# A change to a kernel

A Trainium2 kernel in raw Bass. Each change is traced through the code before it is run; then its result is given, and at the end why.

## The inputs

From the reference program:

~~~python
kernel_name = 'mk_adaln_ffn_d1_seqx_r8_534d3f'
~~~

The reference program's inputs, by name, type and shape:

~~~text
x: float32 [128, 32, 512]
cond_512: float32 [128, 64]
L0_cond_weights: float32 [4, 32, 32, 3]
L0_cond_biases: float32 [4, 32]
L0_cond_mod_w: float32 [4, 32, 64]
L0_cond_mod_b: float32 [4, 32]
L0_ffn_gate_w: float32 [16, 512]
L0_ffn_bias: float32 [16]
L0_ffn_Wg: float32 [16, 256, 512]
L0_ffn_Wu: float32 [16, 256, 512]
L0_ffn_Wd: float32 [16, 512, 256]
L0_ffn_Sg: float32 [256, 512]
L0_ffn_Su: float32 [256, 512]
L0_ffn_Sd: float32 [512, 256]
~~~

## The kernel

This version passes the check below. Parts that the changes do not touch are left out, as marked.

~~~python
from contextlib import ExitStack
import concourse.bass as bass
from concourse import mybir
P = 128
F32 = mybir.dt.float32
F32R = mybir.dt.float32r
BF16 = mybir.dt.bfloat16
I32 = mybir.dt.int32
U32 = mybir.dt.uint32
ALU = mybir.AluOpType
ACT = mybir.ActivationFunctionType
AX_X = mybir.AxisListType.X
def mk_adaln_ffn(nc, x, style, cw, cb, mod_w, mod_b, gate_w, ebias, Wg, Wu, Wd, Sg, Su, Sd, out):
    B, C, L = x.shape
    NL, _, _, K = cw.shape
    SD = style.shape[1]
    E, I, H = Wg.shape
    TOPK = 4
    T = B * C
    G = T // P
    NB = P // C
    HC = H // P
# ... lines 23 to 25 left out
    assert 2 * MAXJOBS == T // P
    COLS = T // P
    PAD = 2 * P
# ... lines 29 to 34 stand in the diff
    WBANK = (2, 3, 6, 7, 0, 1)
    BK = (1 / 8, 3 / 8, 3 / 8, 1 / 8)
    UPK = tuple(2 * b for b in BK)
    x_rows = x.rearrange("b c l -> (b c) l")
    h_rows = nc.dram_tensor("h_rows", [T + PAD, H], F32, kind="Internal").ap()
    lists = nc.dram_tensor("lists", [P * E * COLS, 2], F32, kind="Internal").ap()
    with ExitStack() as ctx:
        def sb(name, shape, dt=F32):
            return ctx.enter_context(nc.sbuf_tensor(name, shape, dt))
        def sem(name):
            return ctx.enter_context(nc.semaphore(name))
        bank = [ctx.enter_context(nc.psum_tensor(f"bank{i}", [P, 512], F32)) for i in range(8)]
        ident = sb("ident", [P, P])
        tri = sb("tri", [P, P], BF16)
        ones = sb("ones", [P, P], BF16)
# ... lines 50 to 53 left out
        tok = sb("tok", [P, 1])
        tok_i = sb("tok_i", [P, 1], I32)
        pad_i = sb("pad_i", [P, 2], I32)
# ... lines 57 to 64 stand in the diff
        sty = sb("sty", [P, SD])
# ... lines 66 to 83 stand in the diff
        wup = [[sb(f"wup{b}_{x}", [P, HC, 2 * I], F32R) for x in ("hi", "lo")] for b in range(2)]
        wdn = [[sb(f"wdn{b}_{x}", [P, IC, H], F32R) for x in ("hi", "lo")] for b in range(2)]
# ... lines 86 to 98 stand in the diff
        z = sb("z", [P, 2, I])
        zt = [sb("zt_hi", [P, 2, IC, P], F32R), sb("zt_lo", [P, 2, IC, P], F32R)]
        logit = sb("logit", [P, E])
# ... lines 102 to 124 left out
        before = sb("before", [P, E + 1, E])
# ... lines 126 to 132 left out
        first = sb("first", [P, E + 1])
        beyond = sb("beyond", [P, E + 1])
        table = sb("table", [P, E + 1, 5], I32)
# ... lines 136 to 142 stand in the diff
        sid_next = sb("sid_next", [P, 1], I32)
        xg = sb("xg", [P, 2, H])
        yb = sb("yb", [P, 2, H])
        names = ("setup_loaded iota_done consts_done dve_step mats_ready modt_ready modt_copied "
                 "s_psum diag_t wts_hi wts_lo dem_psum sqrt_done scales_ready gate_t "
# ... lines 148 to 154 stand in the diff
                 "gather_id b_gathered0 b_gathered1 b_xt_t b_xt_hi b_xt_lo b_up b_sg b_z b_zt_t b_zt_hi b_zt_lo "
                 "b_down b_y scatter_id b_added0 b_added1 landed_pool landed_act landed_dve landed_pe landed_sp").split()
        S = {n: sem(n) for n in names}
# ... lines 158 to 160 left out
        def products(pe, hi, lo, hi_wait=None, lo_wait=None):
            for passes, wait in ((hi, hi_wait), (lo, lo_wait)):
                if wait is not None:
                    pe.wait_ge(*wait)
                for dst, a, b, start, stop in passes:
                    r = pe.matmul(dst, a, b, start=start, stop=stop)
            return r
        def in_passes(dst, fixed, data, fixed_first, first, last):
            order = (lambda f, x: (f, x)) if fixed_first else (lambda f, x: (x, f))
            hi = [(dst,) + order(f[a], x[0]) for f, x in zip(fixed, data) for a in range(2)]
            lo = [(dst,) + order(f[0], x[1]) for f, x in zip(fixed, data)]
            hi = [p + (first and n == 0, False) for n, p in enumerate(hi)]
            lo = [p + (False, last and n == len(lo) - 1) for n, p in enumerate(lo)]
            return hi, lo
# ... lines 175 to 177 left out
        def routed(eng, expert):
# ... lines 179 to 181 left out
            with eng.Fori(0, turns) as p:
                for u in range(2):
                    i = p * 2 + u
                    def one():
                        first = eng.value_load(table[0:1, bass.ds(i, 1), 2], min_val=0, max_val=JOBS)
                        end = eng.value_load(table[0:1, bass.ds(i, 1), 3], min_val=1, max_val=JOBS)
                        expert(i, first, end, 1 - u)
                    if u == 0:
                        one()
# ... lines 191 to 196 stand in the diff
            for l in range(NL):
                for b in range(NB):
                    sp.dma_start(wnat[C * b:C * b + C, l].rearrange("o i k -> o (i k)"),
                                 cw[l].rearrange("o i k -> o (i k)")).then_inc(S["setup_loaded"], 16)
            for b in range(NB):
                sp.dma_start(modb[C * b:C * b + C, :], mod_b.rearrange("l c -> c l"), allow_slow_non_contiguous=True).then_inc(S["setup_loaded"], 16)
                sp.dma_start(cbias[C * b:C * b + C, :], cb.rearrange("l c -> c l"), allow_slow_non_contiguous=True).then_inc(S["setup_loaded"], 16)
            sp.dma_start(modw[:], mod_w.rearrange("l c d -> (l c) d")).then_inc(S["setup_loaded"], 16)
            sp.dma_start(sty[:], style).then_inc(S["setup_loaded"], 16)
            sp.dma_start(gnat[:], gate_w).then_inc(S["setup_loaded"], 16)
            sp.dma_start(biasrow[:], ebias.rearrange("(a e) -> a e", a=1).broadcast_to([P, E])).then_inc(S["setup_loaded"], 16)
            sp.dma_start(wraw[:, 0:IC, :], Sg.rearrange("(m p) h -> p m h", p=P)).then_inc(S["raw_loaded"], 16)
            sp.dma_start(wraw[:, IC:, :], Su.rearrange("(m p) h -> p m h", p=P)).then_inc(S["raw_loaded"], 16)
            sp.dma_start(wdraw[:], Sd.rearrange("(m p) i -> p m i", p=P)).then_inc(S["raw_loaded"], 16)
            for g in range(2):
                sp.dma_start(xraw[:, g, :], x_rows[P * g:P * g + P, :]).then_inc(S[f"x_loaded{g}"], 16)
                sp.dma_start(xbase[:, g, :], x_rows[P * g:P * g + P, :]).then_inc(S[f"base_loaded{g}"], 16)
# ... lines 214 to 228 stand in the diff
                    if tail < 1:
                        sp.dma_start(xbase[:, 1 - par, :], x_rows[bass.ds(P * (g + 1), P), :]).then_inc(S[f"base_loaded{1 - par}"], 16)
            body(0, 0, 0, head=True)
# ... lines 232 to 238 left out
            sp.dma_start(xbase[:, 1, :], x_rows[P * (G - 1):P * G, :]).then_inc(S["base_loaded1"], 16)
            body(G - 1, 1, None, tail=1)
            body(G, 0, None, tail=2)
            sp.wait_ge(S["scattered0"], 16 * TOPK * (G // 2))
            sp.wait_ge(S["scattered1"], 16 * TOPK * (G // 2))
            sp.dma_start(all_lists[:], lists.rearrange("(p n) w -> p n w", p=P)).then_inc(S["lists_loaded"], 16)
            def load_expert(i):
                number = sp.value_load(table[0:1, bass.ds(i, 1), 0], min_val=0, max_val=E - 1)
                sp.dma_start(wraw[:, 0:IC, :], Wg[bass.ds(number, 1)].rearrange("a (m p) h -> p (a m) h", p=P)).then_inc(S["raw_loaded"], 16)
                sp.dma_start(wraw[:, IC:, :], Wu[bass.ds(number, 1)].rearrange("a (m p) h -> p (a m) h", p=P)).then_inc(S["raw_loaded"], 16)
                sp.dma_start(wdraw[:], Wd[bass.ds(number, 1)].rearrange("a (m p) i -> p (a m) i", p=P)).then_inc(S["raw_loaded"], 16)
            sp.wait_ge(S["w_t"], HC + IC)
            sp.wait_ge(S["table_ready"], 1)
# ... lines 252 to 259 left out
        def _(pool):
# ... lines 261 to 264 left out
            pool.memset(ident[:], 0.0).then_inc(S["iota_done"], 1)
            pool.memset(tri[:], 1.0).then_inc(S["iota_done"], 1)
            pool.memset(ones[:], 1.0).then_inc(S["iota_done"], 1)
# ... lines 268 to 272 left out
            pool.wait_ge(S["fill_written"], 16 * (PAD // P + 1))
# ... lines 274 to 276 left out
            def scatter(g, par):
                pool.wait_ge(S["place_ready"], g + 1)
                land(pool)
                for k in range(TOPK):
                    pool.indirect_dma_start(
                        out=lists, out_offset=bass.IndirectOffsetOnAxis(ap=place[:, par, k:k + 1], axis=0),
                        in_=entry[:, par, k, :], in_offset=None).then_inc(S[f"scattered{par}"], 16)
            with pool.Fori(0, G // 2) as it:
                for u in range(2):
# ... lines 286 to 293 stand in the diff
                pool.indirect_dma_start(out=xg[:, u, :], out_offset=None, in_=h_rows,
                                        in_offset=bass.IndirectOffsetOnAxis(ap=gid[:, u, :], axis=0)).then_inc(S[f"b_gathered{u}"], 16)
            start = column(0)
            for u in range(2):
                pool.tensor_copy(gid[:, u, :], all_ids[:, bass.ds(start + u, 1)]).then_inc(S["gather_id"], 1)
# ... lines 299 to 303 left out
            def add(u):
                pool.indirect_dma_start(out=out, out_offset=bass.IndirectOffsetOnAxis(ap=sid[:, u, :], axis=0),
                                        in_=yb[:, u, :], in_offset=None, compute_op=ALU.add).then_inc(S[f"b_added{u}"], 16)
# ... lines 307 to 314 left out
            def job(j, here, ahead):
                for u in range(2):
                    pool.wait_ge(S[f"b_gathered{u}"], 16 * (j + 1))
                    land(pool)
                    pool.tensor_copy(gid[:, u, :], all_ids[:, bass.ds(ahead + u, 1)]).then_inc(S["gather_id"], 1)
# ... lines 320 to 336 left out
            with pool.Fori(0, experts) as i:
                here, ahead = column(i), column(i + 1)
                first = pool.value_load(table[0:1, bass.ds(i, 1), 2], min_val=0, max_val=JOBS)
                last = pool.value_load(table[0:1, bass.ds(i, 1), 4], min_val=0, max_val=JOBS - 1)
                with pool.If(first < last):
                    with pool.Fori(first, last) as j:
                        at = in_lists((j - first) * 2 + here, 0, E * COLS - 4)
# ... lines 344 to 352 left out
        def _(act):
            def weights_hi(n, b, c):
                dst = wup[b][0][:, c, :] if c < HC else wdn[b][0][:, c - HC, :]
                act.wait_ge(S["w_t"], n * (HC + IC) + (c + 1))
# ... lines 357 to 392 stand in the diff
                if tail < 1:
                    act.wait_ge(S["l0_done"], g + 1)
                    first_in(g + 1, 1 - par, k[1])
                if tail < 2:
                    for ph in range(2):
                        act.wait_ge(S["l1_done"], g * 2 + (ph + 1))
# ... lines 399 to 417 stand in the diff
                        act.wait_ge(S["z_ready"], g - 1)
                    act.activation(sg[:, 0, :], bank[6][:, 0:I], ACT.Sigmoid).then_inc(S["sg_ready"], 1)
                if stage:
                    act.wait_ge(S["zt_t"], g)
                    act.activation(zt[0][:, 0].rearrange("p c t -> p (c t)"), bank[7][:, 0:I], ACT.Copy).then_inc(S["zt_hi"], 1)
# ... lines 423 to 432 stand in the diff
                        act.wait_ge(S["mask_ready"], g - 1)
                    act.activation(sig[:], logit[:], ACT.Sigmoid).then_inc(S["sig_ready"], 1)
            act.wait_ge(S["scales_ready"], 1)
# ... lines 436 to 445 left out
            def turned_in(j, u):
                act.wait_ge(S["b_xt_t"], j * 2 + (u + 1))
                act.activation(xt[0][:, u].rearrange("p c t -> p (c t)"), bank[4 + u][:], ACT.Copy).then_inc(S["b_xt_hi"], 1)
# ... lines 449 to 452 left out
            def job(j, ahead, b):
# ... lines 454 to 459 left out
                def z_in(u):
                    act.wait_ge(S["b_zt_t"], j * 2 + (u + 1))
                    act.activation(zt[0][:, u].rearrange("p c t -> p (c t)"), bank[2 + u][:, 0:I], ACT.Copy).then_inc(S["b_zt_hi"], 1)
# ... lines 463 to 480 left out
        def _(dve):
            count = [0]
            def link(ins):
                ins.then_inc(S["dve_step"], 1)
                count[0] += 1
                dve.wait_ge(S["dve_step"], count[0])
# ... lines 487 to 502 stand in the diff
            dve.tensor_scalar(region[:], iota_e[:], float(T), None, ALU.mult)
            link(dve.tensor_scalar(thresh[:], iota_e[:], float(JOB), None, ALU.mult))
            link(dve.tensor_copy(iota_bf[:], iota_b[:]))
# ... lines 506 to 508 left out
            dve.wait_ge(S["setup_loaded"], 16 * (NL * NB + 2 * NB + 4))
# ... lines 510 to 517 left out
            for n in range(K):
                for at, l, terms in plans:
                    if n < len(terms):
# ... lines 521 to 523 left out
                        else:
                            r = dve.scalar_tensor_tensor(out=mats[:, at, :], in0=w(l, k), scalar=c, in1=mats[:, at, :],
                                                         op0=ALU.mult, op1=ALU.add)
                link(r)
# ... lines 528 to 547 stand in the diff
            link(dve.reciprocal(d[:].rearrange("p l g -> p (l g)"), dv[:].rearrange("p l g -> p (l g)")))
            stt = dve.scalar_tensor_tensor
            stt(out=cA[:, 0, :], in0=d[:, 0, :], scalar=SCALE, in1=d[:, 1, :], op0=ALU.mult, op1=ALU.mult)
            stt(out=cA[:, 1, :], in0=s[:, 1, :], scalar=SCALE, in1=s[:, 2, :], op0=ALU.mult, op1=ALU.mult)
            stt(out=cA[:, 2, :], in0=d[:, 2, :], scalar=SCALE, in1=s[:, 3, :], op0=ALU.mult, op1=ALU.mult)
            dve.tensor_scalar(cA[:, 3, :], d[:, 3, :], SCALE, None, ALU.mult)
# ... lines 554 to 567 stand in the diff
                dst = wup[b][1][:, c, :] if c < HC else wdn[b][1][:, c - HC, :]
                hi = wup[b][0][:, c, :] if c < HC else wdn[b][0][:, c - HC, :]
                dve.wait_ge(S["w_hi"], n * (HC + IC) + (c + 1))
                dve.tensor_tensor(dst, bank[WBANK[c]][:], hi.bitcast(F32), ALU.subtract).then_inc(S["w_lo"], 1)
# ... lines 572 to 575 left out
            def step(ins):
                base[1] += 1
                ins.then_inc(S["dve_step"], 1)
                dve.wait_ge(S["dve_step"], base[0] + base[1] if base[2] is None else base[2] + base[1])
            def split(hi, lo, src, ready):
                ins = dve.tensor_copy(hi, src)
                ins.then_inc(ready, 1)
# ... lines 583 to 593 stand in the diff
                if tail < 1:
                    first_in(g + 1, 1 - par, None)
# ... lines 596 to 608 stand in the diff
                    step(dve.tensor_tensor(pos[:], bank[7][:, 0:E], region[:], ALU.add))
                    step(dve.tensor_tensor(hotpos[:], hot[:], pos[:].rearrange("p (a e) -> p a e", a=1).broadcast_to([P, TOPK, E]), ALU.mult))
# ... lines 611 to 614 left out
                    land(dve)
                    dve.tensor_tensor(place[:, par, :], lane_i[:], col_i[:], ALU.add).then_inc(S["place_ready"], 1)
# ... lines 617 to 625 stand in the diff
                    dve.tensor_tensor(z[:, 0, :], z[:, 0, :], bank[6][:, I:2 * I], ALU.mult).then_inc(S["z_ready"], 1)
                    dve.wait_ge(S["zt_hi"], g)
                    dve.tensor_tensor(zt[1][:, 0].rearrange("p c t -> p (c t)"), bank[7][:, 0:I],
                                      zt[0][:, 0].rearrange("p c t -> p (c t)").bitcast(F32), ALU.subtract).then_inc(S["zt_lo"], 1)
                    dve.wait_ge(S["logits_done"], g)
                    step(dve.tensor_copy(lpart[:], bank[0][:, E:2 * E]))
                    dve.tensor_tensor(logit[:], bank[0][:, 0:E], lpart[:], ALU.add).then_inc(S["logit_ready"], 1)
# ... lines 633 to 645 left out
                    if not (early and g < 3):
                        dve.wait_ge(S[f"scattered{1 - par}"], k * (16 * TOPK))
# ... lines 648 to 651 left out
                    dve.wait_ge(S[f"base_loaded{1 - par}"], (k + 1) * 16)
                    if not (early and g < 3):
                        dve.wait_ge(S[f"o_written{1 - par}"], k * 16)
                    dve.tensor_tensor(orow[:, 1 - par, :], xbase[:, 1 - par, :], bank[5][:], ALU.add).then_inc(S["o_ready"], 1)
            assert P * E * COLS == P << 9 and COLS * P == T and P == 1 << 7
            first_in(0, 0, None)
            layer0(0)
# ... lines 659 to 665 stand in the diff
                assert base[1] == per_group, base[1]
                body(it * 2 + 4, 0, it + 1)
# ... lines 668 to 673 left out
            rows = lambda a: a.rearrange("p (a e) -> p a e", a=1).broadcast_to([P, E + 1, E])
# ... lines 675 to 718 left out
                    dve.tensor_tensor(z[:, u, :], sg[:, u, :], bank[u][:, 0:I], ALU.mult).then_inc(S["dve_step"], 1)
# ... lines 720 to 742 left out
            def expert(i, first, end, b):
                at = dve.value_load(table[0:1, bass.ds(i, 1), 1], min_val=0, max_val=(E - 1) * COLS)
# ... lines 745 to 751 left out
        def _(pe):
            pe.wait_ge(S["setup_loaded"], 16 * (NL * NB + 2 * NB + 4))
            pe.wait_ge(S["iota_done"], 9)
            pe.transpose(bank[6][0:SD, 0:P], modw[:], ident[:])
            pe.transpose(bank[6][0:SD, P:2 * P], sty[:], ident[:]).then_inc(S["modt_ready"], 1)
            pe.wait_ge(S["modt_copied"], 1)
            for l in range(NL):
# ... lines 759 to 784 stand in the diff
            def expert_passes(u, x, w, chunks, dst):
                return in_passes(dst, [[w[a][:, c, :] for a in range(2)] for c in range(chunks)],
# ... lines 787 to 795 left out
            def layer0(g):
                if isinstance(g, int) and g == 0:
                    pe.wait_ge(S["w_lo"], HC + IC)
                else:
# ... lines 800 to 810 stand in the diff
                if tail < 2:
                    if stage:
# ... lines 813 to 862 stand in the diff
                    elif not (early and g == 1):
                        pe.wait_ge(S["logit_ready"], g - 1)
# ... lines 865 to 871 left out
                    products(pe, *down(0, 0, bank[5][:]), (S["zt_hi"], g), (S["zt_lo"], g)).then_inc(S["down_done"], 1)
# ... lines 873 to 884 left out
            pe.matmul(bank[7][:, 0:E], ones[:], cum[:, G % 2, :], start=True, stop=True).then_inc(S["count_done"], 1)
# ... lines 886 to 937 left out
def kernel(**inputs):
# ... lines 939 to 948 left out
    B, C, L = inputs["x"].shape
# ... lines 950 to 953 left out
~~~

## The check

Each version is built for the chip and then run in the instruction-level simulator with its race detector on. The run must end, and the outputs must be finite and agree with the reference within bounds. A version can fail by a data race, a semaphore race, a deadlock, NaN or inf, wrong values, a read of memory that it has not written, or a refusal by the build. The simulator fills memory that was never written with NaN and refuses most reads of bytes that still belong to an earlier tile.

## Change 1, to the kernel above

~~~diff
--- before.py
+++ after.py
@@ -29,6 +29,10 @@
     TAPS = (3, 6, 3, 6)
     TAP0 = (0, 3, 9, 12)
     NT = sum(TAPS)
+    UP, SAME, DOWN, SQ = K, K + 1, K + 3, K + 7
+    NM = K + 7
+    Q = P // C
+    W = 2 * L // Q
     SCALE = 1.0 / float(C * K * K) ** 0.5
     assert L == 512 and H == L and C * NB == P and 2 * I == 512 and NL == 4 and K == 3
     JOBS = TOPK * T // JOB + E
@@ -57,8 +61,8 @@
         wnat = sb("wnat", [P, NL, C, K])
         mats = sb("mats", [P, NT + 4, C])
         wsq = sb("wsq", [P, NL, C, K])
-        diag = sb("diag", [P, NT + 4, NB, C])
-        cwt = [sb("cwt_hi", [P, NT, P], F32R), sb("cwt_lo", [P, NT, P], F32R)]
+        big = sb("big", [P, NM + 4, Q, C])
+        cwt = [sb("cwt_hi", [P, NM, P], F32R), sb("cwt_lo", [P, NM, P], F32R)]
         wsqt = sb("wsqt", [P, NL, P])
         modw = sb("modw", [P, SD])
         modwt = sb("modwt", [SD, NL, NB, C])
@@ -66,18 +70,19 @@
         styt = sb("styt", [SD, B])
         modb = sb("modb", [P, NL])
         cbias = sb("cbias", [P, NL])
-        s = sb("s", [P, NL, G])
-        s2 = sb("s2", [P, NL, G])
-        dv = sb("dv", [P, NL, G])
-        d = sb("d", [P, NL, G])
-        cA = sb("cA", [P, NL, G])
-        cB = sb("cB", [P, NL, G])
-        edge = sb("edge", [P, G])
+        s = sb("s", [P, NL, B])
+        s2 = sb("s2", [P, NL, B])
+        dv = sb("dv", [P, NL, B])
+        d = sb("d", [P, NL, B])
+        cA = sb("cA", [P, NL, B])
+        cB = sb("cB", [P, NL, B])
+        edge = sb("edge", [P, B])
+        own = sb("own", [P, 3, G])
         epsb = sb("epsb", [P, 1])
         biasrow = sb("biasrow", [P, E])
         gnat = sb("gnat", [E, H])
         gwt = sb("gwt", [P, HC, 2, E], F32R)
-        listinit = sb("listinit", [P, E * COLS, 2])
+        all_lists = sb("all_lists", [P, E * COLS, 2])
         zrow = sb("zrow", [P, H])
         wraw = sb("wraw", [P, 2 * IC, H])
         wdraw = sb("wdraw", [P, HC, I])
@@ -86,13 +91,14 @@
         xraw = sb("xraw", [P, 2, L])
         xbase = sb("xbase", [P, 2, L])
         x0 = [sb("x0_hi", [P, L + 2], F32R), sb("x0_lo", [P, L + 2], F32R)]
-        x1 = [sb("x1_hi", [P, L + 2], F32R), sb("x1_lo", [P, L + 2], F32R)]
-        x2 = [sb("x2_hi", [P, 2, L + 2], F32R), sb("x2_lo", [P, 2, L + 2], F32R)]
-        x3 = [sb("x3_hi", [P, 2, L + 2], F32R), sb("x3_lo", [P, 2, L + 2], F32R)]
-        t1 = sb("t1", [P, L])
-        t2 = sb("t2", [P, 2, L])
-        t3 = sb("t3", [P, 2, L])
-        hrow = sb("hrow", [P, 2, L])
+        x1p = sb("x1p", [P, 2, 2, L // 2], F32R)
+        x1 = sb("x1", [P, 2, NB, W], F32R)
+        x2 = [sb("x2_hi", [P, NB, W + 1], F32R), sb("x2_lo", [P, NB, W + 1], F32R)]
+        x3 = [sb("x3_hi", [P, NB, W + 2], F32R), sb("x3_lo", [P, NB, W + 2], F32R)]
+        t1 = sb("t1", [P, 2, L // 2])
+        t2 = sb("t2", [P, NB, W])
+        t3 = sb("t3", [P, NB, W + 1])
+        hrow = sb("hrow", [P, 2, NB, L // Q])
         orow = sb("orow", [P, 2, L])
         xt = [sb("xt_hi", [P, 2, HC, P], F32R), sb("xt_lo", [P, 2, HC, P], F32R)]
         sg = sb("sg", [P, 2, I])
@@ -136,7 +142,6 @@
         ahalf = sb("ahalf", [P, E // 2])
         pairs = sb("pairs", [P, 1])
         meta = sb("meta", [P, 3], I32)
-        all_lists = sb("all_lists", [P, E * COLS, 2])
         all_ids = sb("all_ids", [P, E * COLS], I32)
         gid = sb("gid", [P, 2, 1], I32)
         sid = sb("sid", [P, 2, 1], I32)
@@ -148,7 +153,7 @@
                  "raw_loaded w_t w_hi w_lo pads_zero fill_written "
                  "x_loaded0 x_loaded1 base_loaded0 base_loaded1 x0_hi x0_lo "
                  "l0_done l1_done l2_done l3_done t1_ready t2_ready t3_ready h_ready "
-                 "x1_ready x2_ready x3_ready xt_t xt_hi xt_lo up_done sg_ready z_ready "
+                 "x1_ready x1_stacked x2_ready x3_ready xt_t xt_hi xt_lo up_done sg_ready z_ready "
                  "logits_done sig_ready mask_ready prefix_done place_ready zt_t zt_hi zt_lo down_done "
                  "o_ready h_written0 h_written1 o_written0 o_written1 scattered0 scattered1 "
                  "lists_loaded count_done table_ready ids_ready logit_ready "
@@ -191,6 +196,9 @@
                     else:
                         with eng.If(i < experts):
                             one()
+        MATRICES = ((0, 0, K), (1, SAME, 2), (2, DOWN, 4), (None, UP, 1))
+        def of_matrices(src, at, m):
+            return big[:, at:at + m].rearrange("p t q c -> p (t q c)") if src is None else bank[src][:, 0:m * P]
         block = ctx.enter_context(nc.Block())
         @block.sync
         def _(sp):
@@ -214,15 +222,28 @@
             sp.wait_ge(S["consts_done"], 1)
             for n in range(PAD // P):
                 sp.dma_start(h_rows[T + P * n:T + P * n + P, :], zrow[:]).then_inc(S["fill_written"], 16)
-            sp.dma_start(lists.rearrange("(p n) w -> p n w", p=P), listinit[:]).then_inc(S["fill_written"], 16)
+            sp.dma_start(lists.rearrange("(p n) w -> p n w", p=P), all_lists[:]).then_inc(S["fill_written"], 16)
+            def stack(g):
+                sp.wait_ge(S["x1_ready"], g * 2 + 2)
+                if not (isinstance(g, int) and g == 0):
+                    sp.wait_ge(S["l1_done"], g * 2)
+                for q, (plane, src, dst) in enumerate(((1, 0, 1), (0, 0, 0), (1, 0, 0), (0, 1, 0))):
+                    n = W - src - dst
+                    for b in range(NB):
+                        sp.dma_start(x1[C * q:C * q + C, :, b, dst:dst + n].bitcast(F32),
+                                     x1p[C * b:C * b + C, :, plane, src:src + n].bitcast(F32)).then_inc(S["x1_stacked"], 16)
+            stack(0)
             def body(g, par, k, head=False, tail=0):
                 if tail < 2:
                     if tail < 1:
                         sp.wait_ge(S["x0_hi"], g + 1)
                         sp.wait_ge(S["x0_lo"], g + 1)
                         sp.dma_start(xraw[:, par, :], x_rows[bass.ds(P * (g + 2), P), :]).then_inc(S[f"x_loaded{par}"], 16)
+                        stack(g + 1)
                     sp.wait_ge(S["h_ready"], g + 1)
-                    sp.dma_start(h_rows[bass.ds(P * g, P), :], hrow[:, par, :]).then_inc(S[f"h_written{par}"], 16)
+                    for q in range(Q):
+                        sp.dma_start(h_rows[bass.ds(P * g, P), q * (L // Q):(q + 1) * (L // Q)].rearrange("(b c) w -> c b w", b=NB),
+                                     hrow[C * q:C * q + C, par]).then_inc(S[f"h_written{par}"], 16)
                 if not head:
                     sp.wait_ge(S["o_ready"], g)
                     sp.dma_start(out[bass.ds(P * (g - 1), P), :], orow[:, 1 - par, :]).then_inc(S[f"o_written{1 - par}"], 16)
@@ -286,8 +307,8 @@
                     scatter(it * 2 + u, u)
             pool.wait_ge(S["table_ready"], 1)
             pool.wait_ge(S["ids_ready"], 1)
-            pool.wait_ge(S["h_written0"], 16 * (G // 2))
-            pool.wait_ge(S["h_written1"], 16 * (G // 2))
+            pool.wait_ge(S["h_written0"], 16 * Q * (G // 2))
+            pool.wait_ge(S["h_written1"], 16 * Q * (G // 2))
             def column(i):
                 return pool.value_load(table[0:1, bass.ds(i, 1), 1], min_val=0, max_val=(E - 1) * COLS)
             def gather(u):
@@ -357,36 +378,33 @@
                 act.activation(dst, bank[WBANK[c]][:], ACT.Copy).then_inc(S["w_hi"], 1)
             act.wait_ge(S["dem_psum"], 1)
             act.wait_ge(S["consts_done"], 1)
-            act.activation(dv[:].rearrange("p l g -> p (l g)"), bank[5][:, 0:NL * G], ACT.Sqrt,
+            act.activation(dv[:].rearrange("p l g -> p (l g)"), bank[4][:, 0:NL * B], ACT.Sqrt,
                            scale=SCALE * SCALE, bias=epsb[:]).then_inc(S["sqrt_done"], 1)
-            for n in range(3):
-                act.wait_ge(S["diag_t"], n + 1)
-                dst = cwt[0][:, (0, 9, 12)[n]:(3, 12, 18)[n], :].rearrange("p t m -> p (t m)")
-                if n < 2:
-                    act.activation(dst, bank[n][:, 0:3 * P], ACT.Copy).then_inc(S["wts_hi"], 1)
-                else:
-                    act.activation(cwt[0][:, 12:15, :].rearrange("p t m -> p (t m)"), bank[2][:, 0:3 * P], ACT.Copy).then_inc(S["wts_hi"], 1)
-                    act.activation(cwt[0][:, 15:18, :].rearrange("p t m -> p (t m)"), bank[3][:, 0:3 * P], ACT.Copy).then_inc(S["wts_hi"], 1)
-            act.wait_ge(S["mats_ready"], 2)
-            act.activation(cwt[0][:, 3:9, :].rearrange("p t m -> p (t m)"),
-                           diag[:, 3:9].rearrange("p t b c -> p (t b c)"), ACT.Copy).then_inc(S["wts_hi"], 1)
+            for n, (src, at, m) in enumerate(MATRICES):
+                act.wait_ge(S["diag_t"], n + 1) if src is not None else act.wait_ge(S["mats_ready"], 2)
+                act.activation(cwt[0][:, at:at + m, :].rearrange("p t m -> p (t m)"), of_matrices(src, at, m),
+                               ACT.Copy).then_inc(S["wts_hi"], 1)
             act.wait_ge(S["gate_t"], 1)
             act.activation(gwt[:, :, 0, :], bank[6][:, 0:HC * E].rearrange("p (c e) -> p c e", c=HC), ACT.Copy).then_inc(S["wts_hi"], 1)
-            act.wait_ge(S["wts_hi"], 6)
+            act.wait_ge(S["wts_hi"], len(MATRICES) + 1)
             for c in range(HC + IC):
                 weights_hi(0, 0, c)
             def first_in(g, par, k):
                 act.wait_ge(S[f"x_loaded{par}"], 16 * (k + 1))
                 land(act)
-                act.activation(x0[0][:, 1:L + 1], xraw[:, par, :], ACT.Copy, scale=s[:, 0, bass.ds(g, 1)]).then_inc(S["x0_hi"], 1)
-            def evac(g, src, dst, l, done):
-                act.activation(dst, src, ACT.Identity, scale=cA[:, l, bass.ds(g, 1)], bias=cB[:, l, bass.ds(g, 1)]).then_inc(done, 1)
+                act.activation(x0[0][:, 1:L + 1], xraw[:, par, :], ACT.Copy, scale=own[:, 0, bass.ds(g, 1)]).then_inc(S["x0_hi"], 1)
+            def evac(g, samples, src, dst, l, done):
+                for n, b in enumerate(samples):
+                    r = act.activation(dst[:, n], src[:, n], ACT.Identity, scale=cA[:, l, bass.ds(g * NB + b, 1)],
+                                       bias=cB[:, l, bass.ds(g * NB + b, 1)])
+                r.then_inc(done, 1)
             def layer0(g):
                 act.wait_ge(S["l0_done"], g + 1)
                 if not (isinstance(g, int) and g == 0):
                     act.wait_ge(S["x1_ready"], g * 2)
                 land(act)
-                evac(g, bank[0][:], t1[:], 0, S["t1_ready"])
+                act.activation(t1[:], bank[0][:].rearrange("p (w two) -> p two w", two=2), ACT.Identity,
+                               scale=own[:, 1, bass.ds(g, 1)], bias=own[:, 2, bass.ds(g, 1)]).then_inc(S["t1_ready"], 1)
             def body(g, par, k, tail=0):
                 early = isinstance(g, int)
                 stage = not (early and g == 0)
@@ -399,19 +417,22 @@
                         if stage:
                             act.wait_ge(S["x2_ready"], g * 4 - 2 + 2 * ph)
                         land(act)
-                        evac(g, bank[1 + ph][:], t2[:, ph, :], 1, S["t2_ready"])
+                        evac(g, (2 * ph, 2 * ph + 1), bank[1 + ph][:].rearrange("p (b w) -> p b w", b=2),
+                             t2[:, 2 * ph:2 * ph + 2, :], 1, S["t2_ready"])
                 if stage:
                     act.wait_ge(S["xt_t"], g)
-                    act.activation(xt[0][:, 0].rearrange("p c t -> p (c t)"), bank[5][:], ACT.Copy).then_inc(S["xt_hi"], 1)
+                    act.activation(xt[0][:, 0].rearrange("p q (b c) -> p q b c", b=NB),
+                                   bank[5][:].rearrange("p (b q c) -> p q b c", b=NB, q=Q), ACT.Copy).then_inc(S["xt_hi"], 1)
+                if tail < 1:
+                    layer0(g + 1)
                 if tail < 2:
                     for ph in range(2):
                         act.wait_ge(S["l2_done"], g * 2 + (ph + 1))
                         if stage:
                             act.wait_ge(S["x3_ready"], g * 4 - 2 + 2 * ph)
                         land(act)
-                        evac(g, bank[3 + ph][:], t3[:, ph, :], 2, S["t3_ready"])
-                if tail < 1:
-                    layer0(g + 1)
+                        evac(g, (2 * ph, 2 * ph + 1), bank[3 + ph][:].rearrange("p (b w) -> p b w", b=2),
+                             t3[:, 2 * ph:2 * ph + 2, 1:W + 1], 2, S["t3_ready"])
                 if stage:
                     act.wait_ge(S["up_done"], g)
                     if not (early and g == 1):
@@ -423,10 +444,10 @@
                 if tail < 2:
                     act.wait_ge(S["l3_done"], g + 1)
                     if not (early and g < 2):
-                        act.wait_ge(S[f"h_written{par}"], k[0] * 16)
+                        act.wait_ge(S[f"h_written{par}"], k[0] * (16 * Q))
                         act.wait_ge(S["xt_t"], g - 1)
                     land(act)
-                    evac(g, bank[1][:], hrow[:, par, :], 3, S["h_ready"])
+                    evac(g, range(NB), bank[1][:].rearrange("p (b w) -> p b w", b=NB), hrow[:, par], 3, S["h_ready"])
                 if stage:
                     act.wait_ge(S["logit_ready"], g)
                     if not (early and g == 1):
@@ -487,16 +508,17 @@
             flat = lambda a: a.rearrange("p l i k -> p (l i) k")
             dve.memset(zrow[:], 0.0)
             dve.memset(epsb[:], 1e-8)
-            dve.memset(diag[:].rearrange("p t b c -> p (t b c)"), 0.0)
+            dve.memset(big[:].rearrange("p t b c -> p (t b c)"), 0.0)
             for a in range(2):
-                for t in (x0[a], x1[a]):
-                    dve.memset(t[:, 0:L + 2:L + 1].bitcast(F32), 0.0)
-                for t in (x2[a], x3[a]):
-                    dve.memset(t[:, :, 0:L + 2:L + 1].bitcast(F32), 0.0)
+                dve.memset(x0[a][:, 0:L + 2:L + 1].bitcast(F32), 0.0)
+                dve.memset(x1[:, a, :, 0:W:W - 1].bitcast(F32), 0.0)
+                dve.memset(x2[a][:, :, W:W + 1].bitcast(F32), 0.0)
+                dve.memset(x3[a][:, :, W + 1:W + 2].bitcast(F32), 0.0)
+            dve.memset(t3[:, :, 0:1], 0.0)
             link(dve.memset(cum[:].rearrange("p a e -> p (a e)"), 0.0))
             dve.wait_ge(S["iota_done"], 9)
-            link(dve.memset(listinit[:].rearrange("p n w -> p (n w)"), 0.0))
-            dve.tensor_copy(listinit[:, :, 0].rearrange("p (n a) -> p n a", a=2),
+            link(dve.memset(all_lists[:].rearrange("p n w -> p (n w)"), 0.0))
+            dve.tensor_copy(all_lists[:, :, 0].rearrange("p (n a) -> p n a", a=2),
                             pad_i[:].rearrange("p (n a) -> p n a", n=1).broadcast_to([P, E * COLS // 2, 2]))
             link(dve.tensor_copy(iota_e[:], iota_ei[:]))
             dve.tensor_copy(tok[:], tok_i[:])
@@ -528,20 +550,26 @@
             link(dve.tensor_tensor(wsq[:].rearrange("p l i k -> p (l i k)"), wnat[:].rearrange("p l i k -> p (l i k)"),
                                    wnat[:].rearrange("p l i k -> p (l i k)"), ALU.mult))
             link(dve.reduce_sum(mats[:, NT:NT + 4, :].rearrange("p l i -> p (l i)"), flat(wsq[:]), AX_X))
-            for b in range(NB):
-                r = dve.tensor_copy(diag[C * b:C * b + C, :, b, :], mats[C * b:C * b + C])
+            for q in range(Q):
+                rows = slice(C * q, C * q + C)
+                dve.tensor_copy(big[rows, 0:K, q, :], mats[rows, 0:K])
+                dve.tensor_copy(big[rows, SQ:SQ + 4, q, :], mats[rows, NT:NT + 4])
+                lo, hi = max(0, 2 * q - 4), min(Q, 2 * q + 2)
+                dve.tensor_copy(big[rows, UP, lo:hi, :], mats[rows, TAP0[1] + 4 - 2 * q + lo:TAP0[1] + 4 - 2 * q + hi])
+                for at, many, l, back in ((SAME, 2, 2, q), (DOWN, 4, 3, 2 * q + 1)):
+                    for m in range(many):
+                        lo, hi = max(0, back - Q * m), min(Q, back - Q * m + TAPS[l])
+                        if lo < hi:
+                            tap = TAP0[l] + Q * m - back
+                            r = dve.tensor_copy(big[rows, at + m, lo:hi, :], mats[rows, tap + lo:tap + hi])
             r.then_inc(S["mats_ready"], 2)
             dve.wait_ge(S["modt_ready"], 1)
             dve.tensor_copy(styt[:], bank[6][0:SD, P:2 * P])
             dve.tensor_copy(modwt[:], bank[6][0:SD, 0:P].rearrange("d (l a c) -> d l a c", l=NL, a=1).broadcast_to([SD, NL, NB, C])).then_inc(S["modt_copied"], 1)
             dve.wait_ge(S["s_psum"], 1)
-            for b in range(NB):
-                q = slice(C * b, C * b + C)
-                r = dve.tensor_tensor(s[q], bank[4][q].rearrange("p (l g r) -> p l g r", l=NL, r=NB)[:, :, :, b],
-                                      modb[q].rearrange("p (l a) -> p l a", a=1).broadcast_to([C, NL, G]), ALU.add)
-            link(r)
-            link(dve.tensor_tensor(s2[:].rearrange("p l g -> p (l g)"), s[:].rearrange("p l g -> p (l g)"),
-                                   s[:].rearrange("p l g -> p (l g)"), ALU.mult))
+            link(dve.tensor_tensor(s[:], bank[4][:].rearrange("p (l b) -> p l b", l=NL),
+                                   modb[:].rearrange("p (l a) -> p l a", a=1).broadcast_to([P, NL, B]), ALU.add))
+            link(dve.tensor_tensor(s2[:], s[:], s[:], ALU.mult))
             dve.wait_ge(S["diag_t"], 4)
             dve.tensor_copy(wsqt[:].rearrange("p l m -> p (l m)"), bank[5][:]).then_inc(S["modt_copied"], 1)
             dve.wait_ge(S["sqrt_done"], 1)
@@ -554,14 +582,18 @@
             dve.tensor_scalar(cB[:, 0, :], d[:, 1, :], cbias[:, 0:1], None, ALU.mult)
             dve.tensor_scalar(cB[:, 1, :], s[:, 2, :], cbias[:, 1:2], sum(UPK), ALU.mult, ALU.mult)
             dve.tensor_scalar(cB[:, 2, :], s[:, 3, :], cbias[:, 2:3], None, ALU.mult)
-            dve.tensor_scalar(cB[:, 3, :], ones[:, 0:G], cbias[:, 3:4], None, ALU.mult)
-            dve.tensor_scalar(edge[:], s[:, 2, :], cbias[:, 1:2], -UPK[0], ALU.mult, ALU.mult).then_inc(S["scales_ready"], 1)
-            for n, (src, at, m) in enumerate(((bank[0], 0, 3), (bank[1], 9, 3), (bank[2], 12, 3), (bank[3], 15, 3), (None, 3, 6))):
+            dve.tensor_scalar(cB[:, 3, :], ones[:, 0:B], cbias[:, 3:4], None, ALU.mult)
+            link(dve.tensor_scalar(edge[:], s[:, 2, :], cbias[:, 1:2], -UPK[0], ALU.mult, ALU.mult))
+            for b in range(NB):
+                rows = slice(C * b, C * b + C)
+                for n, a in enumerate((s, cA, cB)):
+                    r = dve.tensor_copy(own[rows, n, :], a[rows, 0, :].rearrange("p (g b) -> p g b", b=NB)[:, :, b])
+            r.then_inc(S["scales_ready"], 1)
+            for n, (src, at, m) in enumerate(MATRICES):
                 dve.wait_ge(S["wts_hi"], n + 1)
-                a = diag[:, 3:9].rearrange("p t b c -> p (t b c)") if src is None else src[:, 0:m * P]
-                dve.tensor_tensor(cwt[1][:, at:at + m, :].rearrange("p t m -> p (t m)"), a,
+                dve.tensor_tensor(cwt[1][:, at:at + m, :].rearrange("p t m -> p (t m)"), of_matrices(src, at, m),
                                   cwt[0][:, at:at + m, :].rearrange("p t m -> p (t m)").bitcast(F32), ALU.subtract).then_inc(S["wts_lo"], 1)
-            dve.wait_ge(S["wts_hi"], 6)
+            dve.wait_ge(S["wts_hi"], len(MATRICES) + 1)
             dve.tensor_tensor(gwt[:, :, 1, :], bank[6][:, 0:HC * E].rearrange("p (c e) -> p c e", c=HC),
                               gwt[:, :, 0, :].bitcast(F32), ALU.subtract).then_inc(S["wts_lo"], 1)
             def weights_lo(n, b, c):
@@ -583,11 +615,13 @@
                 return lambda n: (dve.wait_ge(ready, n), dve.tensor_tensor(lo, src, hi.bitcast(F32), ALU.subtract).then_inc(ready, 1))
             def first_in(g, par, k):
                 dve.wait_ge(S["x0_hi"], g + 1)
-                dve.scalar_tensor_tensor(out=x0[1][:, 1:L + 1], in0=xraw[:, par, :], scalar=s[:, 0, bass.ds(g, 1)],
+                dve.scalar_tensor_tensor(out=x0[1][:, 1:L + 1], in0=xraw[:, par, :], scalar=own[:, 0, bass.ds(g, 1)],
                                          in1=x0[0][:, 1:L + 1].bitcast(F32), op0=ALU.mult, op1=ALU.subtract).then_inc(S["x0_lo"], 1)
             def layer0(g):
                 dve.wait_ge(S["t1_ready"], g + 1)
-                split(x1[0][:, 1:L + 1], x1[1][:, 1:L + 1], t1[:], S["x1_ready"])(g * 2 + 1)
+                if not (isinstance(g, int) and g == 0):
+                    dve.wait_ge(S["x1_stacked"], g * (16 * Q * NB))
+                split(x1p[:, 0], x1p[:, 1], t1[:], S["x1_ready"])(g * 2 + 1)
             def body(g, par, k, tail=0):
                 early = isinstance(g, int)
                 stage = tail < 3 and not (early and g == 0)
@@ -596,13 +630,19 @@
                 if tail < 2:
                     for ph in range(2):
                         dve.wait_ge(S["t2_ready"], g * 2 + (ph + 1))
-                        at = t2[:, ph, 0:1] if ph == 0 else t2[:, ph, L - 1:L]
-                        step(dve.tensor_tensor(at, at, edge[:, bass.ds(g, 1)], ALU.add))
-                        split(x2[0][:, ph, 1:L + 1], x2[1][:, ph, 1:L + 1], t2[:, ph, :], S["x2_ready"])(g * 4 + (2 * ph + 1))
+                        two = slice(2 * ph, 2 * ph + 2)
+                        for q, w in ((0, 0), (Q - 1, W - 1)):
+                            at = t2[C * q:C * q + C, two, w]
+                            r = dve.tensor_tensor(at, at, edge[C * q:C * q + C, bass.ds(g * NB + 2 * ph, 2)], ALU.add)
+                        step(r)
+                        split(x2[0][:, two, 0:W], x2[1][:, two, 0:W], t2[:, two, :], S["x2_ready"])(g * 4 + (2 * ph + 1))
                 if stage:
                     dve.wait_ge(S["xt_hi"], g)
-                    dve.tensor_tensor(xt[1][:, 0].rearrange("p c t -> p (c t)"), bank[5][:],
-                                      xt[0][:, 0].rearrange("p c t -> p (c t)").bitcast(F32), ALU.subtract).then_inc(S["xt_lo"], 1)
+                    turned = lambda a: a[:, 0].rearrange("p q (b c) -> p q b c", b=NB)
+                    dve.tensor_tensor(turned(xt[1]), bank[5][:].rearrange("p (b q c) -> p q b c", b=NB, q=Q),
+                                      turned(xt[0]).bitcast(F32), ALU.subtract).then_inc(S["xt_lo"], 1)
+                if tail < 1:
+                    layer0(g + 1)
                 if not (early and g < 2):
                     dve.wait_ge(S["prefix_done"], g - 1)
                     dve.tensor_tensor(cum[:, 1 - par, :], cum[:, par, :], mask[:], ALU.add)
@@ -617,9 +657,13 @@
                 if tail < 2:
                     for ph in range(2):
                         dve.wait_ge(S["t3_ready"], g * 2 + (ph + 1))
-                        split(x3[0][:, ph, 1:L + 1], x3[1][:, ph, 1:L + 1], t3[:, ph, :], S["x3_ready"])(g * 4 + (2 * ph + 1))
-                if tail < 1:
-                    layer0(g + 1)
+                        two = slice(2 * ph, 2 * ph + 2)
+                        last = slice(P - C, P)
+                        samples = bass.ds(g * NB + 2 * ph, 2)
+                        step(dve.tensor_tensor(t3[last, two, 0], bank[7][last, I + 2 * ph:I + 2 * ph + 2], cA[last, 2, samples], ALU.mult))
+                        dve.tensor_tensor(t3[last, two, 0], t3[last, two, 0], cB[last, 2, samples], ALU.add)
+                        step(dve.memset(t3[last, two, W], 0.0))
+                        split(x3[0][:, two, 0:W + 1], x3[1][:, two, 0:W + 1], t3[:, two, :], S["x3_ready"])(g * 4 + (2 * ph + 1))
                 if stage:
                     dve.wait_ge(S["sg_ready"], g)
                     step(dve.tensor_tensor(z[:, 0, :], sg[:, 0, :], bank[6][:, 0:I], ALU.mult))
@@ -659,7 +703,7 @@
             for g in range(3):
                 body(g, g % 2, (g - 1) // 2)
             start, base[1] = base[0] + base[1], 0
-            per_group = 15
+            per_group = 19
             with dve.Fori(0, (G - 6) // 2) as it:
                 base[2] = it * (2 * per_group) + start
                 body(it * 2 + 3, 1, it + 1)
@@ -759,26 +803,25 @@
                 r = pe.matmul(bank[4][:, l * B:(l + 1) * B], modwt[:, l].rearrange("d a c -> d (a c)"), styt[:], start=True, stop=True)
             r.then_inc(S["s_psum"], 1)
             pe.wait_ge(S["mats_ready"], 2)
-            for dst, at, n, done in ((0, 0, 3, 1), (1, 9, 3, 1), (2, 12, 3, 0), (3, 15, 3, 1), (5, NT, 4, 1)):
+            for dst, at, n in [m for m in MATRICES if m[0] is not None] + [(5, SQ, 4)]:
                 for t in range(n):
-                    r = pe.transpose(bank[dst][:, P * t:P * t + P], diag[:, at + t].rearrange("p b c -> p (b c)"), ident[:])
-                if done:
-                    r.then_inc(S["diag_t"], 1)
+                    r = pe.transpose(bank[dst][:, P * t:P * t + P], big[:, at + t].rearrange("p q c -> p (q c)"), ident[:])
+                r.then_inc(S["diag_t"], 1)
             for c in range(HC):
-                r = pe.transpose(bank[6][:, c * E:(c + 1) * E], gnat[:, P * c:P * c + P], ident[0:E, 0:E])
+                r = pe.transpose(bank[6][:, c * E:(c + 1) * E], gnat[:, c:H:HC], ident[0:E, 0:E])
             r.then_inc(S["gate_t"], 1)
             pe.wait_ge(S["modt_copied"], 2)
             for l in range(NL):
-                r = pe.matmul(bank[5][:, l * G:(l + 1) * G], wsqt[:, l, :], s2[:, l, :], start=True, stop=True)
+                r = pe.matmul(bank[4][:, l * B:(l + 1) * B], wsqt[:, l, :], s2[:, l, :], start=True, stop=True)
             r.then_inc(S["dem_psum"], 1)
             def turn_weights(n, c):
                 if c == 0:
                     pe.wait_ge(S["raw_loaded"], n * 48 + 48)
                 for m in range(2 * IC if c < HC else HC):
-                    src = wraw[:, m, P * c:P * c + P] if c < HC else wdraw[:, m, P * (c - HC):P * (c - HC) + P]
+                    src = wraw[:, m, c:H:HC] if c < HC else wdraw[:, m, P * (c - HC):P * (c - HC) + P]
                     r = pe.transpose(bank[WBANK[c]][:, P * m:P * m + P], src, ident[:])
                 r.then_inc(S["w_t"], 1)
-            pe.wait_ge(S["wts_lo"], 6)
+            pe.wait_ge(S["wts_lo"], len(MATRICES) + 1)
             pe.wait_ge(S["sqrt_done"], 1)
             for c in range(HC + IC):
                 turn_weights(0, c)
@@ -800,11 +843,12 @@
                     pe.wait_ge(S["t1_ready"], g)
                 products(pe, *taps(bank[0][:], [(k, x0, k) for k in range(K)]),
                          (S["x0_hi"], g + 1), (S["x0_lo"], g + 1)).then_inc(S["l0_done"], 1)
-            E2, O2 = [[t[:, ph] for t in x2] for ph in range(2)]
-            E3, O3 = [[t[:, ph] for t in x3] for ph in range(2)]
-            def taps(dst, terms, first=True, last=True):
+            def taps(dst, terms):
                 return in_passes(dst, [[cwt[a][:, t, :] for a in range(2)] for t, _, _ in terms],
-                                 [[planes[a][:, at:at + L] for a in range(2)] for _, planes, at in terms], True, first, last)
+                                 [[planes[a][:, at:at + L] for a in range(2)] for _, planes, at in terms], True, True, True)
+            def columns(dst, terms):
+                return in_passes(dst, [[cwt[a][0:n, m, :] for a in range(2)] for m, n, _ in terms],
+                                 [[data(a) for a in range(2)] for _, _, data in terms], True, True, True)
             def body(g, par, tail=0):
                 early = isinstance(g, int)
                 stage = tail < 3 and not (early and g == 0)
@@ -813,50 +857,55 @@
                         pe.wait_ge(S["h_ready"], g)
                         pe.wait_ge(S["t2_ready"], g * 2)
                     for ph in range(2):
-                        products(pe, *taps(bank[1 + ph][:], [(TAP0[1] + 3 + ph - 1 - 2 * dk, x1, 1 + dk) for dk in (-1, 0, 1)]),
-                                 (S["x1_ready"], g * 2 + 1), (S["x1_ready"], g * 2 + 2)).then_inc(S["l1_done"], 1)
+                        both = slice(2 * ph, 2 * ph + 2)
+                        products(pe, *columns(bank[1 + ph][:].rearrange("p (b w) -> p b w", b=2),
+                                              [(UP, P, lambda a: x1[:, a, both, :])]),
+                                 (S["x1_stacked"], (g + 1) * (16 * Q * NB))).then_inc(S["l1_done"], 1)
                 if stage:
                     pe.wait_ge(S["h_ready"], g)
                     if not (early and g == 1):
                         pe.wait_ge(S["o_ready"], g - 1)
                     for c in range(HC):
-                        r = pe.transpose(bank[5][:, P * c:P * c + P], hrow[:, 1 - par, P * c:P * c + P], ident[:])
+                        r = pe.transpose(bank[5][:, P * c:P * c + P], hrow[:, 1 - par, c, :], ident[:])
                     r.then_inc(S["xt_t"], 1)
                 if not (early and g < 2):
                     pe.wait_ge(S["mask_ready"], g - 1)
                     pe.wait_ge(S["zt_lo"], g - 1)
                     pe.matmul(bank[7][:, 0:E], tri[:], mask[:], start=True, stop=False)
                     pe.matmul(bank[7][:, 0:E], ones[:], cum[:, par, :], start=False, stop=True).then_inc(S["prefix_done"], 1)
-                if tail < 2:
-                    if stage:
-                        pe.wait_ge(S["t3_ready"], g * 2)
-                    w0, w1, w2 = (TAP0[2] + n for n in range(3))
-                    even = taps(bank[3][:], [(w1, E2, 1)], last=False), taps(bank[4][:], [(w0, E2, 1), (w2, E2, 2)], last=False)
-                    odd = taps(bank[3][:], [(w0, O2, 0), (w2, O2, 1)], first=False), taps(bank[4][:], [(w1, O2, 1)], first=False)
-                    products(pe, even[0][0] + even[1][0], even[0][1] + even[1][1],
-                             (S["x2_ready"], g * 4 + 1), (S["x2_ready"], g * 4 + 2))
-                    products(pe, *odd[0], (S["x2_ready"], g * 4 + 3), (S["x2_ready"], g * 4 + 4)).then_inc(S["l2_done"], 1)
-                    products(pe, *odd[1]).then_inc(S["l2_done"], 1)
                 if tail < 1:
                     if not (early and g < 2):
                         pe.wait_ge(S["logit_ready"], g - 1)
                     layer0(g + 1)
+                if tail < 2:
+                    if stage:
+                        pe.wait_ge(S["t3_ready"], g * 2)
+                    for ph in range(2):
+                        both = slice(2 * ph, 2 * ph + 2)
+                        edge_hi, edge_lo = columns(bank[7][:, I + 2 * ph:I + 2 * ph + 2],
+                                                   [(SAME + 1, 2 * C, lambda a: x2[a][0:2 * C, both, 0])])
+                        hi, lo = columns(bank[3 + ph][:].rearrange("p (b w) -> p b w", b=2),
+                                         [(SAME, P, lambda a: x2[a][:, both, 0:W]),
+                                          (SAME + 1, 2 * C, lambda a: x2[a][0:2 * C, both, 1:W + 1])])
+                        products(pe, edge_hi + hi, edge_lo + lo, (S["x2_ready"], g * 4 + (2 * ph + 1)),
+                                 (S["x2_ready"], g * 4 + (2 * ph + 2))).then_inc(S["l2_done"], 1)
                 if stage:
                     if not (early and g == 1):
                         pe.wait_ge(S["z_ready"], g - 1)
                     products(pe, *up(0, 0, bank[6][:]), (S["xt_hi"], g), (S["xt_lo"], g)).then_inc(S["up_done"], 1)
                 if tail < 2:
                     pe.wait_ge(S["t2_ready"], g * 2 + 1)
-                    products(pe, *taps(bank[1][:], [(TAP0[3] + 2 * n, E3, n) for n in range(3)], last=False),
-                             (S["x3_ready"], g * 4 + 1), (S["x3_ready"], g * 4 + 2))
+                    hi, lo = columns(bank[1][:].rearrange("p (b w) -> p b w", b=NB),
+                                     [(DOWN + n, P if n < 3 else C,
+                                       lambda a, n=n: x3[a][0:P if n < 3 else C, :, n:n + W - 1:2]) for n in range(4)])
+                    products(pe, hi, [], (S["x3_ready"], g * 4 + 4))
                 if stage:
                     pe.wait_ge(S["z_ready"], g)
                     if not (early and g == 1):
                         pe.wait_ge(S["place_ready"], g - 1)
                     turn_z(0, bank[7]).then_inc(S["zt_t"], 1)
                 if tail < 2:
-                    products(pe, *taps(bank[1][:], [(TAP0[3] + 2 * n + 1, O3, n) for n in range(3)], first=False),
-                             (S["x3_ready"], g * 4 + 3), (S["x3_ready"], g * 4 + 4)).then_inc(S["l3_done"], 1)
+                    products(pe, [], lo).then_inc(S["l3_done"], 1)
                 if stage:
                     if tail < 1:
                         pe.wait_ge(S["t1_ready"], g + 2)
~~~

### Trace

1. Hunks in order.
- Constants UP, SAME, DOWN, SQ, NM, Q, W.
- `big` replaces `diag`; `cwt` has NM matrices.
- s, s2, dv, d, cA, cB, edge become per sample, and `own` is new.
- `all_lists` takes over `listinit`.
- `x1p`, `x1`, `x2`, `x3`, `t1`..`t3`, `hrow` are reshaped; semaphore `x1_stacked` is new.
- `MATRICES` is added. SP gains `stack` and four h DMAs per group; pool's h waits become 16*Q.
- ACT: square root from bank 4, weight copies by `MATRICES`, per-sample `evac`, `layer0` moved.
- DVE: memsets, building `big`, `own`, edge fixes, t3 fixes from bank 7, per_group 19.
- PE: transposes, strided weight slices, layers by `columns`, an edge product into bank 7 columns I..I+3.

2. Constants. P=128; 2*I=512 gives I=256. The left-hand rearrange of bank 4 into `(l b)` with l=4, b=B needs B=128. The taps and `last = slice(P - C, P)` fit C=32, so NB=Q=4, W=256, T=4096, G=32. With K=3: UP=3, SAME=4, DOWN=6, SQ=10, NM=10; `big` has 14 matrices and SQ..SQ+3 is 10..13. In bounds.

3. Building `big`. UP for q=0: lo,hi=0,2, taps 7..8; q=1: 0,4, taps 5..8; q=2: taps 3..6; q=3: 2,4, taps 3..4. All lie inside 3..8. DOWN at q=3: back=7, m=1 fills 3..4, m=2 fills 0..4, m=3 fills 0..1. The last copy issued carries `r.then_inc(S["mats_ready"], 2)`, and the VectorE queue is strict FIFO. Everything else in `big` is zeroed, so nothing unwritten is transposed.

4. Setup counts. PE increments `diag_t` for banks 0, 1, 2 and 5: four, matching `wait_ge(S["diag_t"], 4)`. `wts_hi` and `wts_lo` get four from `MATRICES` plus one for the gate, matching `len(MATRICES) + 1`. Does PE overwrite bank 4 while DVE reads it for `s`? The demodulation matmul waits `modt_copied` 2, which DVE raises on the later wsqt copy. Ordered. ACT's square root finishes before weights by `sqrt_done`.

5. `own` reads s, cA and cB after `link(... edge ...)`, which completes after the earlier DVE writes. ACT reads `own` only after `scales_ready`.

6. Stacking. q=0 writes x1 columns 1..255 from plane 1, q=3 writes 0..254 from plane 0 starting at 1; the holes (column 0 and column 255) hold the memset zeros. One stack is 16 DMAs, 256 counts. Can counts from two groups mix? `stack(g+1)` waits `l1_done` 2(g+1), and both those matmuls follow the wait `(g + 1) * 256`. For g=0: wait 256, then `l1_done` 2, then stack(1) to 512; last, g=31: 8192. DVE refills `x1p` only after `x1_stacked` g*256. No mixing and no early overwrite.

7. Does the moved `layer0` make a cycle? SP body(0) loads xraw for group 2, then stack(1) waits `x1_ready` 4. That comes from DVE `layer0(1)`, fed by ACT `layer0(1)`, fed by PE `layer0(1)`, which PE issues before the second-layer products. ACT reaches it after t2 and, for later g, xt; xt needs `h_ready` g and `o_ready` g-1, both from the preceding body. No edge points back to the blocked SP. h writes of g follow stack(g+1), and ACT waits for h_written only two groups later. No cycle in the printed lines.

8. h layout. Hrow partition (q,c), column w stands for position 4w+q; DMA puts it in column 128q+w. xt chunk q has w on partitions. Weights and gate are taken with `c:H:HC`, so chunk c, partition w is feature 4w+c. Both shared and expert paths agree. `h_written` gets 64 per group, matched by `16 * Q`.

9. x2 has 257 columns, with 256 zero; the neighbour term reads 1:257. x3 has 258; n=3 reads 3..257, 128 elements. t3[...,0] is memset, and the last quadrant is rewritten. Steps per group: two new ones per phase, 15+4=19. The mult is stepped before the in-place add, and the memset step follows the add in the FIFO. Values are covered.

10. Bank 7 edge product. PE runs, per phase, `bank[7][:, I + 2 * ph:I + 2 * ph + 2]` for hi and lo, around the bank 3+ph products. DVE reads `bank[7][last, I + 2 * ph:I + 2 * ph + 2]` after `t3_ready` g*2+ph+1. Is DVE's phase-0 read ordered against PE's phase-1 write? At g=0: PE raises `l2_done` 1 after phase 0, then waits `x2_ready` 3 and 4 only. DVE raised both before reaching the t3 loop. ACT sees `l2_done` 1, writes t3, raises `t3_ready` 1; DVE then reads bank 7 columns 256..257, partitions 96..127. PE meanwhile writes bank 7 columns 258..259 on all 128 partitions. No PE wait lies between that depends on this read; the next one is `x3_ready` 4, after both phases. Unordered, in the same bank and quadrant.

11. Columns are disjoint, so the data bytes do not collide. The Trainium skill's PSUM page says a TensorE write and a VectorE read in one bank × 32-partition quadrant collide whatever the columns, and that guarding must be by bank × quadrant, not address. The conflict holds for g=0 and all later groups.

12. A second pair, from g=2. PE issues `prefix_done` g-1, then layer0(g+1), then the edge product, whose waits are t3_ready 2g and x2_ready 4g+1, 4g+2. DVE finished the x2 splits before its wait on `prefix_done`, and afterwards reads `bank[7][:, 0:E]` for `pos`. PE waits `place_ready` g-1 only later, before `turn_z(0, bank[7])`. So the pos read and the edge write are unordered too, again at disjoint columns of one bank. Formerly nothing from PE touched bank 7 between prefix and that wait.

13. Other uses of bank 7. zt reads are closed by `wait_ge(S["zt_lo"], g - 1)` before the next prefix. A rewrite of the edge columns by the next group follows `x3_ready` 4g+4. Setting start on the edge clears the bits of bank 7, but the prefix group has already stopped, so sums survive. Bank 1's l3 group stays open over turn_z, which is in bank 7; that is harmless.

14. x2 and x3 reuse: DVE's next write waits t2_ready or t3_ready of g+1, after PE's in-order matmuls of g. Clean. `all_lists` is reloaded only after the scatters, which follow `fill_written`.

15. Weighing. The arithmetic, counts and layout all close. What stays open is the pair in step 10, unordered on every schedule from the first group, with the step 12 pair from g=2. Since the check counts PSUM bank conflicts as races, the forecast is a data race on bank 7. The doubt is whether the detector compares whole banks or only bytes, since with bytes alone nothing found here would fail.

Verdict before the run: it fails with a data race (chance of passing: 36 in 100).

### Result

The version failed with a data race.

~~~text
PsumBankConflict: PSUM bank conflict (core 0): DVE READ(bank7) and the earlier PE WRITE(bank7) both use PSUM bank 7, partitions 96-127, and nothing orders them: the earlier instruction is PE instruction #91 and engine DVE is only synchronized with PE instructions through #84.
Prior Instruction I-3551 :  PE Matmult wait:S[x2_ready]>=4 out=[dt.float32@bank7_set+258:[[512, 128], [1, 2]]] in=[dt.float32r@x2_lo_set+514:[[1028, 64], [257, 2]], dt.float32r@cwt_hi_set+640:[[1280, 64], [1, 128]]] start_tensor_calc=False stop_tensor_calc=True tile_size=(64, 128) tile_position=(0, 0) 
Current Instruction I-1992 : DVE TensorTensor wait:S[t3_ready]>=1 out=[dt.float32@t3_set+98688:[[1028, 32], [257, 2]]] in=[dt.float32@bank7_set+49408:[[512, 32], [1, 2]], dt.float32@cA_set+49408:[[512, 32], [1, 2]]] op=AluOpType.mult  update:S[dve_step]++1
~~~

## Trying a fix

Step 10 found this: PE's I-3551 writes bank 7 columns 258..259 (phase 1), while DVE's I-1992, released by `t3_ready` 1, reads phase 0's on partitions 96-127. Both edge writes must precede the first `l2_done`. Step 12's `pos` read can be ordered by a wait for `place_ready` before the edge writes.

~~~diff
--- before.py
+++ after.py
@@ -881,12 +881,14 @@
                     if stage:
                         pe.wait_ge(S["t3_ready"], g * 2)
+                    if not (early and g < 2):
+                        pe.wait_ge(S["place_ready"], g - 1)
+                    products(pe, *columns(bank[7][:, I:I + NB], [(SAME + 1, 2 * C, lambda a: x2[a][0:2 * C, :, 0])]),
+                             (S["x2_ready"], g * 4 + 3), (S["x2_ready"], g * 4 + 4))
                     for ph in range(2):
                         both = slice(2 * ph, 2 * ph + 2)
-                        edge_hi, edge_lo = columns(bank[7][:, I + 2 * ph:I + 2 * ph + 2],
-                                                   [(SAME + 1, 2 * C, lambda a: x2[a][0:2 * C, both, 0])])
                         hi, lo = columns(bank[3 + ph][:].rearrange("p (b w) -> p b w", b=2),
                                          [(SAME, P, lambda a: x2[a][:, both, 0:W]),
                                           (SAME + 1, 2 * C, lambda a: x2[a][0:2 * C, both, 1:W + 1])])
-                        products(pe, edge_hi + hi, edge_lo + lo, (S["x2_ready"], g * 4 + (2 * ph + 1)),
+                        products(pe, hi, lo, (S["x2_ready"], g * 4 + (2 * ph + 1)),
                                  (S["x2_ready"], g * 4 + (2 * ph + 2))).then_inc(S["l2_done"], 1)
                 if stage:
~~~

One four-column group now ends before `l2_done` 2g+1, so every edge read follows it, and a single start flag clears no open partial sum. `place_ready` g-1 puts the `pos` read before it. DVE reaches both signals without `l2_done` of this group: its x2 splits, `layer0(g + 1)` and place precede its t3 loop. The left-out waits around `place`, and any fault the race hid, remain the risk. Chance of passing: 80 in 100.

The patched version deadlocked.

~~~text
DeadlockException: Deadlock detected!
simulate(): machine quiescent with 29 timeline(s) still parked — deadlock:
  core 0 I-1470: parked on SemWait { wait: SyncWait { sync_type: semaphore, id: 128, ant_name: Some("l1_done"), wait_mode: sem_ge_imm, wait_value: Some(63), wait_reg: None }, receive_overhead_ns: 4 }
  core 0 I-2758: parked on SemWait { wait: SyncWait { sync_type: semaphore, id: 132, ant_name: Some("t2_ready"), wait_mode: sem_ge_imm, wait_value: Some(63), wait_reg: None }, receive_overhead_ns: 7 }
  core 0 I-2759: parked on DeviceAcquire { device: Engine { engine: DVE, component: WAIT_STAGE }, role: OTHER, parts: DeviceParts { mask: 65535, mode: 0 } }
  core 0 I-2761: parked on DeviceAcquire { device: Engine { engine: DVE, component: WAIT_STAGE }, role: OTHER, parts: DeviceParts { mask: 65535, mode: 0 } }
[cut]
~~~

### A second try, on top of the first

The bank 7 conflict no longer shows; the run goes on to group 31, where a fault it hid appears. ACT is parked on `l1_done` 63 and DVE on `t2_ready` 63 (the list is cut): both wait for PE's phase 0 in `body(G - 1)`, that is 2 * 31 + 1. Both have finished group 30, so `h_ready` 31 and `t2_ready` 62 are there, and PE likely waits `x1_stacked` 32 * 256 = 8192. DVE's `layer0(31)` has raised `x1_ready` 64, so `stack(31)` was never issued. SP's left-out call for group 30 likely has `tail=1`: its row load would reach group 32, outside `x_rows`, and its `xbase` load is written out by hand. The change put `stack(g + 1)` under `tail < 1`, skipping it there. A repair must issue `stack(G - 1)` by hand beside that load.

~~~diff
--- before.py
+++ after.py
@@ -259,4 +259,5 @@
             body(G - 2, 0, None, tail=1)
             sp.dma_start(xbase[:, 1, :], x_rows[P * (G - 1):P * G, :]).then_inc(S["base_loaded1"], 16)
+            stack(G - 1)
             body(G - 1, 1, None, tail=1)
             body(G, 0, None, tail=2)
~~~

The missing 16 DMAs bring `x1_stacked` from 7936 to 8192, what PE's last group awaits. Their waits, `x1_ready` 64 and `l1_done` 62, are met in group 30, and nothing SP waits for in that group needs this stack, so no cycle arises. If the left-out lines already stack group 31, the count would overrun, but the deadlock speaks against it. The expert phase has not been seen to run yet, and its lines are mostly left out. Chance of passing: 77 in 100.

The patched version passed the check.

The run confirms both patches together; the patched version was not run on a chip. The `place_ready` wait went untested alone. The fault is cured, the rows still stacked by DMA. Given up: phase 0's products no longer start before phase 1's x2 splits, and they wait for the whole `place`. "must precede" is too strong: edges outside bank 7 could also work. So is "A repair must issue": a guard in `body` that also runs the last `stack` could work. The second try inferred SP's call for group 30; the context of its diff prints it as `body(G - 2, 0, None, tail=1)`. No printed line of the deadlock message shows PE's wait, so that PE stood at `x1_stacked` rests on the code and on the pass.

## Why change 1 failed

The rule that decides the race is in the Trainium skill's PSUM page: two engines are kept apart by bank × 32-partition quadrant, disjoint columns included. Before the change no PE write came to bank 7 between the prefix product and the wait for `place_ready`, and the t3 split read SBUF alone. On a chip, an overlap of the two would end in error 1004 and wrong read data.

The runs showed a second fault, one of counting. A wait for (g + 1) * 256 on `x1_stacked` needs one `stack` for each of the 32 groups. `stack(0)` stands alone and the others sat under `tail < 1`, beside a load of group g + 2. That load has rows only up to g = 29, so the stacks ended at group 30. Before the change, layer 1 read x1 straight from DVE's split and needed nothing from SP.

The trace in hindsight. Step 10 decided it, with the right pair. The result settles step 15's doubt: disjoint columns of one bank count.

Step 6, "last, g=31: 8192", is false, as the deadlock and the pass with `stack(G - 1)` bear out. SP's `tail < 1` branch loads group g+2, so it must stop at g=G-3, and the stacks end at 31 × 256 = 7936. Step 15, "counts and layout all close", falls with it; step 7 sought only a cycle, and a wait starves without one.

Step 12's second pair is real in the code, though no run reported it; the patched version orders it by waiting for `place_ready` before the edge product.

To carry over. When a change parks a small product in spare columns of a PSUM bank, check every other engine's access to that bank by bank and quadrant, the next phase's write included. When it adds a per-group producer inside a prefetch guard, count its issues at the tail.
